# A change to a kernel

A Trainium2 kernel in raw Bass for eight cores. Each change is traced through the code before it is run; then its result is given, and at the end why.

## The inputs

The reference program's inputs, by name, type and shape, before any split over the cores:

~~~text
L0_attn_x: float32 [8, 2048, 1024]
L0_attn_Wq: float32 [1024, 1024]
L0_attn_Wk: float32 [1024, 1024]
L0_attn_Wv: float32 [1024, 1024]
L0_attn_Wo: float32 [1024, 1024]
L0_ffn_cn_w1: float32 [1024, 1024]
L0_ffn_cn_b1: float32 [1024]
L0_ffn_cn_w2: float32 [1024, 512]
L0_ffn_cn_b2: float32 [512]
L0_ffn_cn_w3: float32 [512, 256]
L0_ffn_cn_b3: float32 [256]
L0_ffn_cn_w4: float32 [256, 1]
L0_ffn_cn_b4: float32 [1]
L0_ffn_gc_w1: float32 [1024, 512]
L0_ffn_gc_b1: float32 [512]
L0_ffn_gc_w2: float32 [512, 256]
L0_ffn_gc_b2: float32 [256]
L0_ffn_gc_w3: float32 [256, 1]
L0_ffn_gc_b3: float32 [1]
L0_ffn_adaptive_range: float32 [1]
~~~

## The kernel

This version passes the check below. Parts that the changes do not touch are left out, as marked.

~~~python
import numpy as np
import concourse.bass as bass
import concourse.mybir as mybir
from concourse.bass_utils import run_bass_kernel_spmd
from contextlib import ExitStack
F32 = mybir.dt.float32
F16 = mybir.dt.float16
AF = mybir.ActivationFunctionType
ALU = mybir.AluOpType
AX = mybir.AxisListType
S = 2048
D = 1024
NCH = 8
NTT = 16
NKT = 16
QT = 512
NQT = 4
FT = 256
NF = S // FT
NCY = 3 * NF
NG = NCH * NQT
BATCHES = [3, 3, 3, 3, 2, 2]
LN_EPS = 1e-5
ATT_EPS = 1e-6
FILL = [[(0, 2), (2, 3), (3, 9)], [(9, 11), (11, 12), (12, 18)], [(18, 21), (21, 24), (24, 24)]]
KV = [1, 5, 10]
def build_nc():
    nc = bass.Bass("TRN2", target_bir_lowering=False)
    x_h = nc.dram_tensor("x", [S, D], F32, kind="ExternalInput")
    wqT = nc.dram_tensor("wqT", [D, D], F32, kind="ExternalInput")
    wkT = nc.dram_tensor("wkT", [D, D], F32, kind="ExternalInput")
    wvT = nc.dram_tensor("wvT", [D, D], F32, kind="ExternalInput")
    woT = nc.dram_tensor("woT", [D, D], F32, kind="ExternalInput")
    w1_h = nc.dram_tensor("w1", [D, D], F32, kind="ExternalInput")
    w2_h = nc.dram_tensor("w2", [D, 512], F32, kind="ExternalInput")
    w3_h = nc.dram_tensor("w3", [512, 256], F32, kind="ExternalInput")
    gw1_h = nc.dram_tensor("gw1", [D, 512], F32, kind="ExternalInput")
    gw2_h = nc.dram_tensor("gw2", [512, 256], F32, kind="ExternalInput")
    ident_s = nc.dram_tensor("ident", [128, 128], F32, kind="ExternalInput")
    bias_s = nc.dram_tensor("bias", [128, 20], F32, kind="ExternalInput")
    sc3_s = nc.dram_tensor("sc3", [1, 3], F32, kind="ExternalInput")
    w4gc_s = nc.dram_tensor("w4gc", [128, 4], F32, kind="ExternalInput")
    out_h = nc.dram_tensor("out", [S, D], F32, kind="ExternalOutput")
    qk_d = nc.dram_tensor("qk_d", [2 * NCH, 128, 2 * S], F16, kind="Internal")
    v_d = nc.dram_tensor("v_d", [S, D], F32, kind="Internal")
    with ExitStack() as ctx:
        def sbt(name, shape, dt=F32):
            return ctx.enter_context(nc.sbuf_tensor(name, shape, dt))
        def sem(name):
            return ctx.enter_context(nc.semaphore(name))
        A = sbt("slotA", [128, 16384])
        B = sbt("slotB", [128, 16384])
        C = sbt("slotC", [128, 16384])
# ... lines 54 to 56 left out
        wblk = [sbt("wblk0", [128, 1024]), sbt("wblk1", [128, 1024])]
        co = sbt("co", [128, 6 * FT])
        ident = sbt("identb", [128, 128])
        bias = sbt("biasb", [128, 20])
        sc3 = sbt("sc3b", [128, 3])
        w4gc = sbt("w4gcb", [128, 4])
        onesk = sbt("onesk", [128, 64])
        small = sbt("small", [128, 240])
        ps = [ctx.enter_context(nc.psum_tensor(f"sc{i}", [128, 1024], F32)) for i in range(3)]
        acc_b = ctx.enter_context(nc.psum_tensor("accp", [128, 512], F32))
        den_b = ctx.enter_context(nc.psum_tensor("denp", [128, 512], F32))
        bank = [ps[i // 2][:, (i % 2) * 512:(i % 2) * 512 + 512] for i in range(6)]
        bank += [acc_b[:, :], den_b[:, :]]
        th, ka, kb, km, al, be = (co[:, i * FT:(i + 1) * FT] for i in range(6))
        x_in = [sem(f"x_in{r}") for r in range(8)]
        const_in = sem("const_in")
# ... lines 73 to 75 left out
        gw_in = sem("gw_in")
        gw2_in = sem("gw2_in")
        wv_in = [sem(f"wv_in{i}") for i in range(4)]
        blk_in = [sem("blk_in0"), sem("blk_in1")]
        wo_in = [sem("wo_in0"), sem("wo_in1")]
        qkv_in = [sem("qkv_in0"), sem("qkv_in1")]
        v_st = [sem(f"v_st{r}") for r in range(4)]
        qk_st = [sem("qk_st0"), sem("qk_st1")]
        xre_in = [sem("xre_in0"), sem("xre_in1")]
        out_st = [sem("out_st0"), sem("out_st1")]
        ms_done = sem("ms_done")
        bn_done = sem("bn_done")
        ag_done = sem("ag_done")
        lnv = sem("lnv")
        std_done = sem("std_done")
        xnt_done = sem("xnt_done")
        axn_done = sem("axn_done")
        xtp_done = sem("xtp_done")
        xhi_done = sem("xhi_done")
        xlo_done = sem("xlo_done")
        gmm_done = sem("gmm_done")
        gact_done = sem("gact_done")
        gcoef_done = sem("gcoef_done")
        mtmp_done = sem("mtmp_done")
        mspl_done = sem("mspl_done")
        w2s_done = sem("w2s_done")
        rep_done = sem("rep_done")
        s1t_done = sem("s1t_done")
        s1_done = sem("s1_done")
        a_done = sem("a_done")
        p1c_done = sem("p1c_done")
        uv_done = sem("uv_done")
        mixt_done = sem("mixt_done")
        mix_done = sem("mix_done")
        ge_done = sem("ge_done")
        sp_done = sem("sp_done")
        c2_done = sem("c2_done")
        c3_done = sem("c3_done")
        c4_done = sem("c4_done")
        th_done = sem("th_done")
        kv_done = sem("kv_done")
        abt_done = sem("abt_done")
        ab_done = sem("ab_done")
        fin_done = sem("fin_done")
        wvh_done = sem("wvh_done")
        wvl_done = sem("wvl_done")
        vprj_done = sem("vprj_done")
        va_done = sem("va_done")
        wbh_done = sem("wbh_done")
        wbl_done = sem("wbl_done")
        prj_done = sem("prj_done")
        qkhi_done = sem("qkhi_done")
        qklo_done = sem("qklo_done")
        wos_done = sem("wos_done")
        sc_done = sem("sc_done")
        sig_done = sem("sig_done")
        av_done = sem("av_done")
        asum_done = sem("asum_done")
        raw_done = sem("raw_done")
        den_done = sem("den_done")
        rcp_done = sem("rcp_done")
        nrm_done = sem("nrm_done")
        ahi_done = sem("ahi_done")
        alo_done = sem("alo_done")
        wo_done = sem("wo_done")
        res_done = sem("res_done")
        tw_done = sem("tw_done")
        oadd_done = sem("oadd_done")
        block = ctx.enter_context(nc.Block())
        xn_hi = A16[:, 0:16384]
        xn_lo = A16[:, 16384:32768]
# ... lines 147 to 165 left out
        v_uv = [B[:, r * 4096 + 2048: r * 4096 + 4096] for r in range(2)]
        g1_hl = [B16[:, 16384:18432], B16[:, 18432:20480]]
        g2_hl = [B16[:, 20480:21504], B16[:, 21504:22528]]
        s1_hl = [B16[:, 22528:23552], B16[:, 23552:24576]]
        g3_hl = [B16[:, 24576:25088], B16[:, 25088:25600]]
        w3_hl = [B16[:, 25600:26624], B16[:, 26624:27648]]
        gring = [B[:, 13824 + r * 512: 14336 + r * 512] for r in range(3)]
        w4_hl = [B16[:, 30720:30976], B16[:, 30976:31232]]
        p1sb = [B[:, 15872:16128], B[:, 16128:16384]]
# ... lines 175 to 192 left out
        recip = co[:, 512:1024]
        cnb1, cnb2, cnb3 = bias[:, 0:8], bias[:, 8:12], bias[:, 12:14]
        gb1, gb2 = bias[:, 14:18], bias[:, 18:20]
        rstd, nmr = small[:, 0:16], small[:, 16:32]
        ab = small[:, 32:64]
# ... lines 198 to 206 left out
        def sums_upto(i):
            return (i // NKT) * 15 + max(i % NKT, 1)
        def x_tile(t):
            return bass.AP(x_h, t * 128 * 1024, [[1024, 128], [1, 1024]])
        def rows(src, kc, n):
            return bass.AP(src, kc * 128 * n, [[n, 128], [1, n]])
        def chunks(src, nk, n):
            return bass.AP(src, 0, [[n, 128], [128 * n, nk], [1, n]])
        def v_cols(i):
            return bass.AP(wvT, (i % 2) * 512 * D + (i // 2) * 512, [[D, 128], [128 * D, 4], [1, 512]])
        def qk_rows(n):
            return bass.AP(qk_d, n * 128 * 2 * S, [[2 * S, 128], [1, 2 * S]])
        def v_pair(pair):
            return bass.AP(v_d, pair * 128, [[D, 128], [128 * D, NKT], [1, 128]])
        def pair_cols(src, pair):
            return bass.AP(src, pair * 128, [[D, 128], [128 * D, 8], [1, 128]])
        def two(a):
            return a.unsqueeze(1).broadcast_to([128, 2, FT])
        def as2(a):
            return a.rearrange("p (c t) -> p c t", c=2)
        @block.sync
        def _(sp):
# ... lines 229 to 235 left out
            for t in range(4, 8):
                sp.dma_start(x_sb[t], x_tile(t)).then_inc(x_in[t], 16)
            sp.dma_start(bias[:, :], bias_s.ap()).then_inc(const_in, 16)
            sp.dma_start(sc3[:, :], bass.AP(sc3_s, 0, [[0, 128], [1, 3]])).then_inc(const_in, 16)
            sp.dma_start(w4gc[:, :], w4gc_s.ap()).then_inc(const_in, 16)
# ... lines 241 to 266 left out
            for n in range(2 * NCH):
# ... lines 268 to 279 left out
                sp.wait_ge(qklo_done, 4 * (n + 1))
                sp.dma_start(qk_rows(n), qkst[n % 2]).then_inc(qk_st[n % 2], 16)
            for r in range(4):
                sp.wait_ge(v_st[r], 16 * 8)
            for r in range(2):
                sp.wait_ge(qk_st[r], 16 * 8)
            sp.wait_ge(a_done, 24 * NF)
            for pair in range(NCH):
# ... lines 288 to 312 left out
        def _(pool):
            pool.wait_ge(xnt_done, 2)
            pool.tensor_tensor(axn, xnt[0], xnt[1], ALU.add).then_inc(axn_done, 1)
            for t in range(2, NTT):
                pool.wait_ge(xnt_done, t + 1)
                pool.wait_ge(axn_done, t - 1)
                pool.tensor_tensor(axn, axn, xnt[t % 2], ALU.add).then_inc(axn_done, 1)
        @block.tensor
        def _(pe):
            def transposes(t):
                pe.wait_ge(xnt_done, t + 1)
                if t >= 2:
                    pe.wait_ge(xlo_done, t - 1)
                for c in range(NCH):
                    tp = pe.transpose(ps[t % 2][:, c * 128:(c + 1) * 128],
                                      xnt[t % 2][:, c * 128:(c + 1) * 128], ident[:, :])
                tp.then_inc(xtp_done, 1)
            def values(h, t):
# ... lines 331 to 337 left out
                for kc in range(NCH):
                    if kc % 4 == 0 and t == 0:
                        pe.wait_ge(wvl_done, 2 * h + kc // 4 + 1)
                    ks = slice(kc * 512, (kc + 1) * 512)
# ... lines 342 to 346 left out
            def queries_keys(n):
                whi, wlo = w16[n % 3]
                pe.wait_ge(wbl_done, n + 1)
                for qt in range(NQT):
# ... lines 351 to 362 left out
                    mm.then_inc(prj_done, 1)
            def layer1(f, lo, hi):
                for u in range(lo, hi):
                    oc, m = u // 3, u % 3
                    b = bank[u % 4][:, 0:FT]
                    if f == 0 and u < 4:
                        pe.wait_ge(qklo_done, 8 * NCH - 4 + u + 1)
                    else:
                        v = 24 * f + u - 4
                        if v % 3 == 0:
                            pe.wait_ge(p1c_done, v // 3 + 1)
                        else:
                            pe.wait_ge(uv_done, 2 * (v // 3) + v % 3)
                    if u == 0:
                        pe.wait_ge(s1_done, 2 * (f + 1))
                    if f == 0:
                        pe.wait_ge(mspl_done, 24)
                    for kc in range(4):
                        if m == 0:
                            rh = s1_hl[0][:, kc * FT:(kc + 1) * FT]
                            rl = s1_hl[1][:, kc * FT:(kc + 1) * FT]
                        else:
                            c = kc + 4 if m == 1 else kc
                            rh = xhv[:, c, f * FT:(f + 1) * FT]
                            rl = xlv[:, c, f * FT:(f + 1) * FT]
                        wh = m_hi[m][kc][:, oc * 128:(oc + 1) * 128]
                        wl = m_lo[m][kc][:, oc * 128:(oc + 1) * 128]
                        pe.matmul(b, wh, rh, start=(kc == 0), stop=False)
                        pe.matmul(b, wh, rl, start=False, stop=False)
                        mm = pe.matmul(b, wl, rh, start=False, stop=(kc == 3))
                    mm.then_inc(a_done, 1)
# ... lines 394 to 414 left out
                for kc in range(8):
                    mm = pe.matmul(bank[7][:, oc:oc + 1],
                                   gw1_sb[:, kc * 512 + oc * 128: kc * 512 + (oc + 1) * 128],
                                   gcin[:, kc:kc + 1], start=(kc == 0), stop=(kc == 7))
            mm.then_inc(gmm_done, 1)
            queries_keys(2)
            pe.wait_ge(gact_done, 5)
            pe.wait_ge(gw2_in, 16)
            for oc in range(2):
                for kc in range(4):
                    mm = pe.matmul(bank[6][:, oc:oc + 1],
                                   gw2_sb[:, kc * 256 + oc * 128: kc * 256 + (oc + 1) * 128],
                                   gch1[:, kc:kc + 1], start=(kc == 0), stop=(kc == 3))
            mm.then_inc(gmm_done, 1)
            queries_keys(3)
            pe.wait_ge(gact_done, 7)
            pe.wait_ge(rep_done, 6)
            for kc in range(2):
                mm = pe.matmul(bank[7][:, 0:1], w3g_rep[:, kc * 128:(kc + 1) * 128],
                               gch2[:, kc:kc + 1], start=(kc == 0), stop=(kc == 1))
            mm.then_inc(gmm_done, 1)
            for n in range(4, 2 * NCH):
                queries_keys(n)
            layer1(0, 0, 24)
            for f in range(NF):
                for c in range(3):
                    cy = 3 * f + c
                    if cy == 0:
                        pe.wait_ge(gact_done, 8)
                        pe.wait_ge(w2s_done, 6)
                    else:
                        pe.wait_ge(th_done, cy)
                        if c == 1 and f > 0:
                            pe.wait_ge(ab_done, f)
                    for kc in range(8):
                        pe.wait_ge(sp_done, 14 * cy + 2 * (kc // 2) + 2)
                        rh = g1_hl[0][:, kc * FT:(kc + 1) * FT]
                        rl = g1_hl[1][:, kc * FT:(kc + 1) * FT]
                        for oc in range(4):
                            o = kc * 512 + oc * 128
                            b = bank[4 + oc][:, 0:FT]
                            pe.matmul(b, w2_hl[0][:, o:o + 128], rh, start=(kc == 0), stop=False)
                            pe.matmul(b, w2_hl[0][:, o:o + 128], rl, start=False, stop=False)
                            mm = pe.matmul(b, w2_hl[1][:, o:o + 128], rh, start=False, stop=(kc == 7))
                            if kc == 7:
                                mm.then_inc(c2_done, 1)
                    if f + 1 < NF:
                        layer1(f + 1, *FILL[c][0])
                    for kc in range(4):
                        pe.wait_ge(sp_done, 14 * cy + 8 + 2 * (kc // 2) + 2)
                        rh = g2_hl[0][:, kc * FT:(kc + 1) * FT]
                        rl = g2_hl[1][:, kc * FT:(kc + 1) * FT]
                        for oc in range(2):
                            o = kc * 256 + oc * 128
                            b = bank[4 + oc][:, 0:FT]
                            pe.matmul(b, w3_hl[0][:, o:o + 128], rh, start=(kc == 0), stop=False)
                            pe.matmul(b, w3_hl[0][:, o:o + 128], rl, start=False, stop=False)
                            mm = pe.matmul(b, w3_hl[1][:, o:o + 128], rh, start=False, stop=(kc == 3))
                            if kc == 3:
                                mm.then_inc(c3_done, 1)
                    if c == 0 and f > 0:
                        pe.wait_ge(kv_done, 10 * f)
                        for h in range(2):
                            hs = slice(h * 128, (h + 1) * 128)
                            pe.matmul(bank[7][:, 2 * h:2 * h + 1], km[0:1, hs], one[0:1, :],
                                      start=True, stop=True)
                            mm = pe.matmul(bank[7][:, 2 * h + 1:2 * h + 2], ka[0:1, hs], one[0:1, :],
                                           start=True, stop=True)
                        mm.then_inc(abt_done, 1)
                    if f + 1 < NF:
                        layer1(f + 1, *FILL[c][1])
                    pe.wait_ge(sp_done, 14 * (cy + 1))
                    for kc in range(2):
                        rh = g3_hl[0][:, kc * FT:(kc + 1) * FT]
                        rl = g3_hl[1][:, kc * FT:(kc + 1) * FT]
                        ws = slice(kc * 128, (kc + 1) * 128)
                        pe.matmul(bank[6][:, 0:FT], w4_hl[0][:, ws], rh, start=(kc == 0), stop=False)
                        pe.matmul(bank[6][:, 0:FT], w4_hl[0][:, ws], rl, start=False, stop=False)
                        mm = pe.matmul(bank[6][:, 0:FT], w4_hl[1][:, ws], rh, start=False, stop=(kc == 1))
                    mm.then_inc(c4_done, 1)
                    if f + 1 < NF:
                        layer1(f + 1, *FILL[c][2])
            def score_step(i):
                kt, qc, pair = i % NKT, (i // NKT) % NQT, i // 64
                q, k = q_hl[pair % 2], k_hl[pair % 2]
                b = ps[i % 3]
                if i % 64 == 0:
                    pe.wait_ge(qkv_in[pair % 2], 48 * (pair // 2 + 1))
                if i >= 3:
                    pe.wait_ge(sig_done, i - 2)
                kh, kl = slice(kt * 128, (kt + 1) * 128), slice(S + kt * 128, S + (kt + 1) * 128)
                qh, ql = slice(qc * QT, (qc + 1) * QT), slice(S + qc * QT, S + (qc + 1) * QT)
                pe.matmul(b[:, 0:512], k[0:64, kh], q[0:64, qh], start=True, stop=False)
                pe.matmul(b[:, 512:1024], k[64:128, kh], q[64:128, qh], start=True, stop=False)
                pe.matmul(b[:, 0:512], k[0:64, kl], q[0:64, qh], start=False, stop=False)
                pe.matmul(b[:, 512:1024], k[64:128, kl], q[64:128, qh], start=False, stop=False)
                pe.matmul(b[:, 0:512], k[0:64, kh], q[0:64, ql], start=False, stop=True)
                pe.matmul(b[:, 512:1024], k[64:128, kh], q[64:128, ql],
                          start=False, stop=True).then_inc(sc_done, 1)
            def value_step(i):
                kt, n, pair = i % NKT, i // NKT, i // 64
                v, w = v_sb[pair % 2], sig[i % 6]
                pe.wait_ge(sig_done, i + 1)
                if kt == 0 and n > 0:
                    pe.wait_ge(raw_done, n)
                pe.matmul(acc_b[0:64, :], v[:, kt * 128: kt * 128 + 64], w[:, 0:512],
                          start=(kt == 0), stop=(kt == NKT - 1))
                pe.matmul(acc_b[64:128, :], v[:, kt * 128 + 64: kt * 128 + 128], w[:, 512:1024],
                          start=(kt == 0), stop=(kt == NKT - 1)).then_inc(av_done, 1)
            def denominators(n):
                pe.wait_ge(asum_done, 15 * (n + 1))
                if n > 0:
                    pe.wait_ge(rcp_done, n)
                else:
                    pe.wait_ge(ab_done, NF)
                pe.matmul(den_b[0:64, :], onesk[:, :], asum[n % 2][:, 0:512], start=True, stop=True)
                pe.matmul(den_b[64:128, :], onesk[:, :], asum[n % 2][:, 512:1024],
                          start=True, stop=True).then_inc(den_done, 1)
            pe.wait_ge(th_done, NCY)
            behind = range(0)
            for n in range(NG):
                i = n * NKT
                for b, size in enumerate(BATCHES):
                    for r in range(size):
                        score_step(i + r)
                    if n == 0 and b == 0:
                        pe.wait_ge(kv_done, 10 * NF)
                        for h in range(2):
# ... lines 543 to 548 left out
                    for step in behind:
                        value_step(step)
                    if n > 0 and b == 1:
                        denominators(n - 1)
                    behind = range(i, i + size)
# ... lines 554 to 576 left out
        def _(dve):
# ... lines 578 to 580 left out
            def stats(t):
                g, r = t // 4, t % 4
                dve.wait_ge(x_in[t % 8], 16 * (t // 8 + 1))
                for h in range(2):
                    dve.bn_stats(bnst[:, r * 12 + h * 6: r * 12 + h * 6 + 6],
                                 x_sb[t % 8][:, h * 512:(h + 1) * 512]).then_inc(bn_done, 1)
                dve.wait_ge(bn_done, 2 * (t + 1))
                if g > 0 and r == 0:
                    dve.wait_ge(lnv, 7 * g)
                dve.bn_aggr(mv[:, 2 * r:2 * r + 2], bnst[:, r * 12:(r + 1) * 12]).then_inc(ag_done, 1)
# ... lines 591 to 607 left out
            def low_half(t):
                ts_ = slice(t * 128, (t + 1) * 128)
                dve.wait_ge(xhi_done, t + 1)
                dve.tensor_tensor(xlv[:, :, ts_], ps[t % 2].ap().rearrange("p (c t) -> p c t", c=NCH),
                                  xhv[:, :, ts_], ALU.subtract).then_inc(xlo_done, 1)
            def value_weights(i):
                h, ks = i // 2, slice((i % 2) * 2048, (i % 2 + 1) * 2048)
                dve.wait_ge(wvh_done, i + 1)
                dve.tensor_tensor(wv_lo[h][:, ks], wv_st[h][:, ks], wv_hi[h][:, ks],
                                  ALU.subtract).then_inc(wvl_done, 1)
# ... lines 618 to 638 left out
            def low_weights(n):
                dve.wait_ge(wbh_done, n + 1)
                dve.tensor_tensor(w16[n % 3][1], wblk[n % 2][:, :], w16[n % 3][0],
                                  ALU.subtract).then_inc(wbl_done, 1)
            def low_results(g):
                n, o = g // 4, (g % 4) * QT
                st = qkst[n % 2]
                dve.wait_ge(qkhi_done, g + 1)
                dve.tensor_tensor(st[:, S + o: S + o + QT], bank[g % 4], st[:, o:o + QT],
                                  ALU.subtract).then_inc(qklo_done, 1)
            def combine(j):
# ... lines 650 to 652 left out
                if j == 0:
                    dve.wait_ge(vprj_done, 2 * NTT)
                    dve.wait_ge(w2s_done, 2)
                    dve.wait_ge(gmm_done, 1)
                else:
                    dve.wait_ge(mspl_done, 6 * j)
                dve.tensor_copy(m_hi[0][j], wa).then_inc(mspl_done, 1)
                dve.tensor_tensor(mtmp, wc, wa, ALU.subtract if first else ALU.add).then_inc(mtmp_done, 1)
                dve.wait_ge(mspl_done, 6 * j + 1)
                dve.tensor_tensor(m_lo[0][j], wa, m_hi[0][j], ALU.subtract).then_inc(mspl_done, 1)
                dve.wait_ge(mspl_done, 6 * j + 2)
                dve.wait_ge(mtmp_done, 2 * j + 1)
                if first:
                    dve.scalar_tensor_tensor(wa, wa, -1.0, wc, ALU.mult,
                                             ALU.subtract).then_inc(mtmp_done, 1)
                else:
                    dve.tensor_tensor(wa, wc, wa, ALU.subtract).then_inc(mtmp_done, 1)
                for m, src in ((1, mtmp), (2, wa)):
                    if m == 2:
                        dve.wait_ge(mtmp_done, 2 * j + 2)
                    dve.tensor_copy(m_hi[m][j], src).then_inc(mspl_done, 1)
                    dve.wait_ge(mspl_done, 6 * j + 2 * m + 1)
                    dve.tensor_tensor(m_lo[m][j], src, m_hi[m][j], ALU.subtract).then_inc(mspl_done, 1)
            def net_tables():
                dve.wait_ge(const_in, 64)
                dve.wait_ge(gmm_done, 2)
                for kc in range(2):
                    dve.tensor_copy(w3g_rep[:, kc * 128:(kc + 1) * 128],
                                    w4gc[:, 2 + kc:3 + kc].broadcast_to([128, 128])).then_inc(rep_done, 1)
                dve.tensor_scalar(b4h, sc3[:, 0:1], 0.5, None, ALU.mult).then_inc(rep_done, 1)
                dve.tensor_scalar(gb3h, sc3[:, 1:2], 0.5, None, ALU.mult).then_inc(rep_done, 1)
                dve.tensor_scalar(coef_a, sc3[:, 2:3], 0.3, None, ALU.mult).then_inc(rep_done, 1)
                dve.tensor_scalar(coef_t, sc3[:, 2:3], 0.7, None, ALU.mult).then_inc(rep_done, 1)
            def late_weights():
                dve.wait_ge(w3_in, 16)
                dve.wait_ge(prj_done, 8 * NCH)
                dve.wait_ge(qk_st[0], 16 * NCH)
                dve.tensor_copy(w3_hl[0], w3_st).then_inc(w2s_done, 1)
                dve.wait_ge(w2s_done, 3)
# ... lines 692 to 698 left out
            def sums(f):
                fs = slice(f * FT, (f + 1) * FT)
                if f == 0:
                    dve.wait_ge(xlo_done, NTT)
                    dve.wait_ge(wbl_done, 2 * NCH)
                    dve.wait_ge(prj_done, 8 * NCH - 4)
                else:
                    dve.wait_ge(s1_done, 2 * f)
                    if f > 1:
                        dve.wait_ge(mixt_done, 12 * (f - 1))
                for h in range(2):
                    src = xhv if h == 0 else xlv
                    t4 = wblk[h].ap().rearrange("p (c t) -> p c t", c=4)
                    dve.tensor_tensor(t4[:, 0:2, :], src[:, 0:2, fs], src[:, 4:6, fs],
                                      ALU.add).then_inc(s1t_done, 1)
                    dve.tensor_tensor(t4[:, 2:4, :], src[:, 2:4, fs], src[:, 6:8, fs],
                                      ALU.subtract).then_inc(s1t_done, 1)
                dve.wait_ge(s1t_done, 5 * f + 4)
                dve.tensor_tensor(wblk[0][:, :], wblk[0][:, :], wblk[1][:, :],
                                  ALU.add).then_inc(s1t_done, 1)
                dve.wait_ge(s1t_done, 5 * f + 5)
                if f > 0:
                    dve.wait_ge(a_done, 24 * (f - 1) + 22)
                dve.tensor_copy(s1_hl[0], wblk[0][:, :]).then_inc(s1_done, 1)
                dve.wait_ge(s1_done, 2 * f + 1)
                dve.tensor_tensor(s1_hl[1], wblk[0][:, :], s1_hl[0],
                                  ALU.subtract).then_inc(s1_done, 1)
            def adds(f, lo, hi):
                for u in range(lo, hi):
                    oc, m = u // 3, u % 3
                    if m == 0:
                        continue
                    k = 8 * f + oc
                    dve.wait_ge(p1c_done, k + 1)
                    dve.wait_ge(a_done, 24 * f + u + 1)
                    dst = (u_sb if m == 1 else v_uv)[f % 2][:, oc * FT:(oc + 1) * FT]
                    if u == 1 and f == 0:
                        dve.wait_ge(mspl_done, 24)
                    if u == 1 and f == 1:
                        dve.wait_ge(gmm_done, 4)
                        dve.wait_ge(w2s_done, 4)
                    dve.tensor_tensor(dst, bank[u % 4][:, 0:FT], p1sb[k % 2],
                                      ALU.add).then_inc(uv_done, 1)
            def split(pc, dst, o):
                cy, k = pc // 7, pc % 7
                dve.wait_ge(ge_done, 14 * cy + 2 * (k + 1))
                if cy > 0:
                    if k < 4:
                        dve.wait_ge(c2_done, 4 * cy)
                    elif k < 6:
                        dve.wait_ge(c3_done, 2 * cy)
                    else:
                        dve.wait_ge(c4_done, cy)
                dve.tensor_copy(dst[0][:, o:o + 512], gring[pc % 3]).then_inc(sp_done, 1)
                dve.wait_ge(sp_done, 2 * pc + 1)
                dve.tensor_tensor(dst[1][:, o:o + 512], gring[pc % 3], dst[0][:, o:o + 512],
                                  ALU.subtract).then_inc(sp_done, 1)
            def mix(f, c, q):
                pc = 7 * (3 * f + c) + q
                u = as2(u_sb[f % 2][:, q * 512:(q + 1) * 512])
                v = as2(v_uv[f % 2][:, q * 512:(q + 1) * 512])
                dst = as2(gring[pc % 3])
                n = 12 * f + (q if c == 1 else 4 + 2 * q)
                dve.wait_ge(sp_done, 2 * (pc - 2) if q > 2 else 2 * (pc - q))
                if q == 0:
                    dve.wait_ge(kv_done, 10 * f + KV[c - 1])
                    dve.wait_ge(uv_done, 16 * (f + 1))
                if c == 1:
                    dve.tensor_tensor(dst, v, two(ka), ALU.mult).then_inc(mixt_done, 1)
                    dve.wait_ge(mixt_done, n + 1)
                    dve.tensor_tensor(dst, dst, u, ALU.add).then_inc(mix_done, 1)
                else:
                    tmp = as2(wblk[0][:, 0:512])
                    if q > 0:
                        dve.wait_ge(mix_done, 8 * f + 4 + q)
                    else:
                        dve.wait_ge(s1_done, 2 * min(f + 2, NF))
                    dve.tensor_tensor(dst, v, two(be), ALU.mult).then_inc(mixt_done, 1)
                    dve.tensor_tensor(tmp, u, two(al), ALU.mult).then_inc(mixt_done, 1)
                    dve.wait_ge(mixt_done, n + 2)
                    dve.tensor_tensor(dst, dst, tmp, ALU.add).then_inc(mix_done, 1)
            def couple(f, c):
                k = 10 * f + ([0] + KV)[c]
                dve.wait_ge(th_done, 3 * f + c + 1)
                if f == 0 and c == 0:
                    dve.wait_ge(gcoef_done, 2)
                if c == 0:
                    if f > 0:
                        dve.wait_ge(abt_done, f)
                    dve.tensor_scalar(ka, th, coef_a, coef_b, ALU.mult,
                                      ALU.add).then_inc(kv_done, 1)
                elif c == 1:
                    dve.tensor_scalar(kb, th, coef_a, coef_b, ALU.mult,
                                      ALU.add).then_inc(kv_done, 1)
                    dve.wait_ge(kv_done, k + 1)
                    dve.tensor_tensor(km, ka, kb, ALU.mult).then_inc(kv_done, 1)
                    dve.tensor_tensor(be, ka, kb, ALU.add).then_inc(kv_done, 1)
                    dve.wait_ge(kv_done, k + 2)
                    dve.tensor_scalar(al, km, -1.0, 1.0, ALU.mult,
                                      ALU.add).then_inc(kv_done, 1)
                else:
                    dve.tensor_scalar(kb, th, coef_a, coef_b, ALU.mult,
                                      ALU.add).then_inc(kv_done, 1)
# ... lines 802 to 811 left out
            for n in range(2 * NCH):
                for qt in range(NQT):
                    if n == 2 * NCH - 1 and qt == 1:
                        sums(0)
                    low_results(4 * n + qt)
                    if qt == 0 and n + 2 < 2 * NCH:
                        low_weights(n + 2)
                if n in (1, 2, 3, 4):
# ... lines 820 to 828 left out
            dve.tensor_scalar(coef_b, coef_b, 0.1, None, ALU.add).then_inc(gcoef_done, 1)
            dve.wait_ge(qk_st[1], 16 * NCH)
            for q in range(4):
                split(q, g1_hl, q * 512)
            sums(1)
            for f in range(NF):
                for c in range(3):
                    pc = 7 * (3 * f + c)
                    more = f + 1 < NF
                    split(pc + 4, g2_hl, 0)
                    split(pc + 5, g2_hl, 512)
                    if more:
                        adds(f + 1, *FILL[c][0])
                    split(pc + 6, g3_hl, 0)
                    if more:
                        adds(f + 1, *FILL[c][1])
                    if c < 2:
                        lo, hi = FILL[c][2]
                        couple(f, c)
                        mix(f, c + 1, 0)
                        mix(f, c + 1, 1)
                        if more:
                            adds(f + 1, lo, (lo + hi) // 2)
                        split(pc + 7, g1_hl, 0)
                        mix(f, c + 1, 2)
                        split(pc + 8, g1_hl, 512)
                        if more:
                            adds(f + 1, (lo + hi) // 2, hi)
                        mix(f, c + 1, 3)
                        split(pc + 9, g1_hl, 1024)
                        split(pc + 10, g1_hl, 1536)
                    else:
                        if more:
                            for q in range(4):
                                split(pc + 7 + q, g1_hl, q * 512)
                        couple(f, c)
                        if f + 2 < NF:
                            sums(f + 2)
            def scale_tables():
                dve.wait_ge(ab_done, NF)
                dve.tensor_tensor(s_x, abv[:, :, 0], rstd, ALU.mult).then_inc(fin_done, 1)
                dve.tensor_tensor(s_t, abv[:, :, 1], rstd, ALU.mult).then_inc(fin_done, 1)
                dve.tensor_tensor(b_p, abv[:, :, 0], abv[:, :, 1], ALU.add).then_inc(fin_done, 1)
                dve.tensor_tensor(b_m, abv[:, :, 0], abv[:, :, 1], ALU.subtract).then_inc(fin_done, 1)
                dve.wait_ge(fin_done, 4)
                dve.tensor_scalar(s_x, s_x, 1.0, None, ALU.add).then_inc(fin_done, 1)
                dve.tensor_scalar(s_tn, s_t, -1.0, None, ALU.mult).then_inc(fin_done, 1)
                dve.tensor_tensor(b_p, b_p, nmr, ALU.mult).then_inc(fin_done, 1)
                dve.tensor_tensor(b_m, b_m, nmr, ALU.mult).then_inc(fin_done, 1)
            def split_wo(kc):
                ks = slice(kc * 1024, (kc + 1) * 1024)
                dve.wait_ge(wo_in[kc % 2], 16 * (kc // 2 + 1))
                dve.tensor_copy(wo_hi[:, ks], xre[kc % 2]).then_inc(wos_done, 1)
                dve.wait_ge(wos_done, 2 * kc + 1)
                dve.tensor_tensor(wo_lo[:, ks], xre[kc % 2], wo_hi[:, ks],
                                  ALU.subtract).then_inc(wos_done, 1)
            def normalise(n):
                dve.wait_ge(den_done, n + 1)
                dve.reciprocal(recip, den_b[:, :]).then_inc(rcp_done, 1)
                dve.wait_ge(rcp_done, n + 1)
                dve.wait_ge(raw_done, n + 1)
                dve.tensor_tensor(recip, raw, recip, ALU.mult).then_inc(nrm_done, 1)
                o = (n // NQT) * S + (n % NQT) * QT
                dve.wait_ge(nrm_done, n + 1)
                dve.tensor_copy(at_hi[:, o:o + QT], recip).then_inc(ahi_done, 1)
                dve.wait_ge(ahi_done, n + 1)
                dve.tensor_tensor(at_lo[:, o:o + QT], recip, at_hi[:, o:o + QT],
                                  ALU.subtract).then_inc(alo_done, 1)
            for n in range(NG):
                acc = asum[n % 2]
                for kt in range(1, NKT):
                    i = n * NKT + kt
                    dve.wait_ge(sig_done, i + 1)
                    if kt == 1:
                        if n > 1:
                            dve.wait_ge(den_done, n - 1)
                        dve.scalar_tensor_tensor(acc, sig[(i - 1) % 6], ATT_EPS / 128.0, sig[i % 6],
                                                 ALU.add, ALU.add).then_inc(asum_done, 1)
                    else:
                        dve.wait_ge(asum_done, n * 15 + kt - 1)
                        dve.tensor_tensor(acc, acc, sig[i % 6], ALU.add).then_inc(asum_done, 1)
                    if kt == 3 and n > 0:
                        normalise(n - 1)
                if n == 0:
# ... lines 913 to 916 left out
            for t in range(NTT):
                r = t % 2
                dve.wait_ge(res_done, 2 * (t + 1))
                for k, (dst, src, s) in enumerate(((0, 2, s_t), (3, 1, s_t), (1, 3, s_tn), (2, 0, s_tn))):
                    dve.scalar_tensor_tensor(rest[r][:, dst * 256:(dst + 1) * 256],
                                             xre[r][:, src * 256:(src + 1) * 256], s[:, t:t + 1],
                                             rest[r][:, dst * 256:(dst + 1) * 256],
                                             ALU.mult, ALU.add).then_inc(tw_done, 1)
                dve.wait_ge(tw_done, 4 * (t + 1))
# ... lines 926 to 930 left out
        def _(act):
            def normal(t):
                act.wait_ge(x_in[t % 8], 16 * (t // 8 + 1))
                act.wait_ge(lnv, 7 * (t // 4 + 1))
                if t >= 2:
                    act.wait_ge(xtp_done, t - 1)
                    act.wait_ge(axn_done, max(t - 2, 1))
                act.activation(xnt[t % 2], x_sb[t % 8], AF.Identity, bias=nmr[:, t:t + 1],
                               scale=rstd[:, t:t + 1]).then_inc(xnt_done, 1)
            def high_half(t):
                ts_ = slice(t * 128, (t + 1) * 128)
                act.wait_ge(xtp_done, t + 1)
                act.copy(xhv[:, :, ts_],
                         ps[t % 2].ap().rearrange("p (c t) -> p c t", c=NCH)).then_inc(xhi_done, 1)
            def deviations(g):
                act.wait_ge(lnv, 7 * g + 1)
                act.activation(std, ve, AF.Sqrt).then_inc(std_done, 1)
            def value_weights(i):
                h, ks = i // 2, slice((i % 2) * 2048, (i % 2 + 1) * 2048)
                act.wait_ge(wv_in[i], 16)
                act.copy(wv_hi[h][:, ks], wv_st[h][:, ks]).then_inc(wvh_done, 1)
            def values_out(i):
                act.wait_ge(vprj_done, i + 1)
                if i >= 4:
                    act.wait_ge(v_st[i % 4], 16 * (i // 4))
                act.copy(vst[i % 4], bank[4 + i % 4]).then_inc(va_done, 1)
            def high_weights(n):
                act.wait_ge(blk_in[n % 2], 16 * (n // 2 + 1))
                if n >= 3:
                    act.wait_ge(prj_done, 4 * (n - 2))
                act.copy(w16[n % 3][0], wblk[n % 2][:, :]).then_inc(wbh_done, 1)
            def high_results(g):
                n, o = g // 4, (g % 4) * QT
                act.wait_ge(prj_done, g + 1)
                if g % 4 == 0:
                    if n >= 2:
                        act.wait_ge(qk_st[n % 2], 16 * (n // 2))
                    elif n == 0:
                        for r in range(4):
                            act.wait_ge(v_st[r], 16 * 8)
                act.copy(qkst[n % 2][:, o:o + QT], bank[g % 4]).then_inc(qkhi_done, 1)
# ... lines 972 to 976 left out
            value_weights(1)
            for t in range(NTT):
                if t + 2 < NTT:
                    if t % 4 == 2:
                        deviations((t + 2) // 4)
                    normal(t + 2)
                if t + 1 < NTT:
                    high_half(t + 1)
                if t in (10, 11):
                    value_weights(t - 8)
                values_out(t)
            high_weights(0)
            for t in range(NTT):
                values_out(NTT + t)
                if t == 0:
                    high_weights(1)
            def p1_copies(f, lo, hi):
                for u in range(lo, hi):
                    if u % 3 == 0:
                        k = 8 * f + u // 3
                        act.wait_ge(a_done, 24 * f + u + 1)
                        if k >= 2:
                            act.wait_ge(uv_done, 2 * (k - 1))
                        act.copy(p1sb[k % 2], bank[u % 4][:, 0:FT]).then_inc(p1c_done, 1)
            def gelu_pair(cy, k):
                pc = 7 * cy + k
                f, c = cy // 3, cy % 3
                for e in range(2):
                    dst = gring[pc % 3][:, e * FT:(e + 1) * FT]
                    if k < 4:
                        oc = 2 * k + e
                        if c == 0:
                            act.wait_ge(uv_done, 2 * (8 * f + oc) + 1)
                            src = u_sb[f % 2][:, oc * FT:(oc + 1) * FT]
                            if pc >= 3:
                                act.wait_ge(sp_done, 2 * (pc - 2))
                        else:
                            act.wait_ge(mix_done, 8 * f + 4 * (c - 1) + k + 1)
                            src = dst
                        b = cnb1[:, oc:oc + 1]
                    elif k < 6:
                        oc = 2 * (k - 4) + e
                        act.wait_ge(c2_done, 4 * cy + oc + 1)
                        act.wait_ge(sp_done, 2 * (pc - 2))
                        src, b = bank[4 + oc][:, 0:FT], cnb2[:, oc:oc + 1]
                    else:
                        act.wait_ge(c3_done, 2 * cy + e + 1)
                        act.wait_ge(sp_done, 2 * (pc - 2))
                        src, b = bank[4 + e][:, 0:FT], cnb3[:, e:e + 1]
                    act.activation(dst, src, AF.Gelu, bias=b).then_inc(ge_done, 1)
            def ab_copy(f):
                act.wait_ge(abt_done, f + 1)
                act.copy(ab[:, 4 * f:4 * f + 4], bank[7][:, 0:4]).then_inc(ab_done, 1)
            act.wait_ge(const_in, 64)
            for n in range(2 * NCH):
                for qt in range(NQT):
                    high_results(4 * n + qt)
                    if qt == 0 and n + 2 < 2 * NCH:
                        high_weights(n + 2)
                if n == 0:
                    act.wait_ge(gmm_done, 1)
                    act.copy(gcin, bank[6][:, 0:8]).then_inc(gact_done, 1)
                elif n == 1:
                    act.wait_ge(gmm_done, 2)
                    for oc in range(4):
                        act.activation(gch1[:, oc:oc + 1], bank[7][:, oc:oc + 1], AF.Gelu,
                                       bias=gb1[:, oc:oc + 1]).then_inc(gact_done, 1)
                elif n == 2:
                    act.wait_ge(gmm_done, 3)
                    for oc in range(2):
                        act.activation(gch2[:, oc:oc + 1], bank[6][:, oc:oc + 1], AF.Gelu,
                                       bias=gb2[:, oc:oc + 1]).then_inc(gact_done, 1)
                elif n == 3:
                    act.wait_ge(gmm_done, 4)
                    act.wait_ge(rep_done, 6)
                    act.activation(thg, bank[7][:, 0:1], AF.Tanh, bias=gb3h,
                                   scale=0.5).then_inc(gact_done, 1)
            act.wait_ge(qk_st[0], 16 * NCH)
            p1_copies(0, 0, 24)
            for k in range(4):
                gelu_pair(0, k)
            for f in range(NF):
                for c in range(3):
                    cy = 3 * f + c
                    more = f + 1 < NF
                    gelu_pair(cy, 4)
                    gelu_pair(cy, 5)
                    if more:
                        p1_copies(f + 1, *FILL[c][0])
                    gelu_pair(cy, 6)
                    if c == 0 and f > 0:
                        ab_copy(f - 1)
                    if more:
                        p1_copies(f + 1, *FILL[c][1])
                    if c == 2 and more:
                        for k in range(4):
                            gelu_pair(cy + 1, k)
                    act.wait_ge(c4_done, cy + 1)
                    if cy > 0:
                        act.wait_ge(kv_done, 10 * ((cy - 1) // 3) + KV[(cy - 1) % 3])
                    act.activation(th, bank[6][:, 0:FT], AF.Tanh, bias=b4h,
                                   scale=0.5).then_inc(th_done, 1)
                    if c < 2:
                        lo, hi = FILL[c][2]
                        if more:
                            p1_copies(f + 1, lo, (lo + hi) // 2)
                        gelu_pair(cy + 1, 0)
                        gelu_pair(cy + 1, 1)
                        if more:
                            p1_copies(f + 1, (lo + hi) // 2, hi)
                        gelu_pair(cy + 1, 2)
                        gelu_pair(cy + 1, 3)
            for i in range(NG * NKT):
                act.wait_ge(sc_done, i + 1)
                if i >= 6:
# ... lines 1092 to 1094 left out
                if i == BATCHES[0] - 1:
                    ab_copy(NF - 1)
                elif i % NKT == BATCHES[0] - 1:
                    n = i // NKT - 1
                    act.wait_ge(av_done, NKT * (n + 1))
# ... lines 1100 to 1106 left out
            for t in range(NTT):
# ... lines 1108 to 1113 left out
                act.activation(rv[:, 0:4:3, :], xv[:, 0:4:3, :], AF.Identity,
                               bias=b_p[:, t:t + 1], scale=s_x[:, t:t + 1]).then_inc(res_done, 1)
                act.activation(rv[:, 1:3, :], xv[:, 1:3, :], AF.Identity,
                               bias=b_m[:, t:t + 1], scale=s_x[:, t:t + 1]).then_inc(res_done, 1)
    return nc
_NC_CACHE = {}
def _get_nc():
    if "nc" not in _NC_CACHE:
        _NC_CACHE["nc"] = build_nc()
    return _NC_CACHE["nc"]
def _prep_shared(inputs):
    f32 = np.float32
    def g(k):
        return np.asarray(inputs[k], dtype=f32)
    def cols(k, n):
        return np.ascontiguousarray(g(k).reshape(n, 128).T)
    return {
# ... lines 1131 to 1139 left out
        "ident": np.eye(128, dtype=f32),
        "bias": np.concatenate([cols("L0_ffn_cn_b1", 8), cols("L0_ffn_cn_b2", 4),
                                cols("L0_ffn_cn_b3", 2), cols("L0_ffn_gc_b1", 4),
                                cols("L0_ffn_gc_b2", 2)], axis=1),
# ... lines 1144 to 1148 left out
def kernel(**inputs):
    x = np.asarray(inputs["L0_attn_x"], dtype=np.float32)
    shared = _prep_shared(inputs)
    in_maps = []
    for i in range(8):
        m = dict(shared)
        m["x"] = np.ascontiguousarray(x[i])
        in_maps.append(m)
    nc = _get_nc()
    res = run_bass_kernel_spmd(nc, in_maps, core_ids=list(range(8)))
    return np.stack([np.asarray(res.results[i]["out"]) for i in range(8)], axis=0)
~~~

## The check

Each version is built for the chip and then run in the instruction-level simulator with its race detector on. The run must end, and the outputs must be finite and agree with the reference within bounds. A version can fail by a data race, a semaphore race, a deadlock, NaN or inf, wrong values, a read of memory that it has not written, or a refusal by the build. The simulator fills memory that was never written with NaN and refuses most reads of bytes that still belong to an earlier tile.

## Change 1, to the kernel above

~~~diff
--- before.py
+++ after.py
@@ -108,6 +108,7 @@
         mixt_done = sem("mixt_done")
         mix_done = sem("mix_done")
         ge_done = sem("ge_done")
+        gh_done = sem("gh_done")
         sp_done = sem("sp_done")
         c2_done = sem("c2_done")
         c3_done = sem("c3_done")
@@ -447,7 +448,7 @@
                         if c == 1 and f > 0:
                             pe.wait_ge(ab_done, f)
                     for kc in range(8):
-                        pe.wait_ge(sp_done, 14 * cy + 2 * (kc // 2) + 2)
+                        pe.wait_ge(sp_done, 7 * cy + kc // 2 + 1)
                         rh = g1_hl[0][:, kc * FT:(kc + 1) * FT]
                         rl = g1_hl[1][:, kc * FT:(kc + 1) * FT]
                         for oc in range(4):
@@ -461,7 +462,7 @@
                     if f + 1 < NF:
                         layer1(f + 1, *FILL[c][0])
                     for kc in range(4):
-                        pe.wait_ge(sp_done, 14 * cy + 8 + 2 * (kc // 2) + 2)
+                        pe.wait_ge(sp_done, 7 * cy + 4 + kc // 2 + 1)
                         rh = g2_hl[0][:, kc * FT:(kc + 1) * FT]
                         rl = g2_hl[1][:, kc * FT:(kc + 1) * FT]
                         for oc in range(2):
@@ -483,7 +484,7 @@
                         mm.then_inc(abt_done, 1)
                     if f + 1 < NF:
                         layer1(f + 1, *FILL[c][1])
-                    pe.wait_ge(sp_done, 14 * (cy + 1))
+                    pe.wait_ge(sp_done, 7 * (cy + 1))
                     for kc in range(2):
                         rh = g3_hl[0][:, kc * FT:(kc + 1) * FT]
                         rl = g3_hl[1][:, kc * FT:(kc + 1) * FT]
@@ -742,15 +743,6 @@
             def split(pc, dst, o):
                 cy, k = pc // 7, pc % 7
                 dve.wait_ge(ge_done, 14 * cy + 2 * (k + 1))
-                if cy > 0:
-                    if k < 4:
-                        dve.wait_ge(c2_done, 4 * cy)
-                    elif k < 6:
-                        dve.wait_ge(c3_done, 2 * cy)
-                    else:
-                        dve.wait_ge(c4_done, cy)
-                dve.tensor_copy(dst[0][:, o:o + 512], gring[pc % 3]).then_inc(sp_done, 1)
-                dve.wait_ge(sp_done, 2 * pc + 1)
                 dve.tensor_tensor(dst[1][:, o:o + 512], gring[pc % 3], dst[0][:, o:o + 512],
                                   ALU.subtract).then_inc(sp_done, 1)
             def mix(f, c, q):
@@ -759,7 +751,7 @@
                 v = as2(v_uv[f % 2][:, q * 512:(q + 1) * 512])
                 dst = as2(gring[pc % 3])
                 n = 12 * f + (q if c == 1 else 4 + 2 * q)
-                dve.wait_ge(sp_done, 2 * (pc - 2) if q > 2 else 2 * (pc - q))
+                dve.wait_ge(sp_done, pc - 2 if q > 2 else pc - q)
                 if q == 0:
                     dve.wait_ge(kv_done, 10 * f + KV[c - 1])
                     dve.wait_ge(uv_done, 16 * (f + 1))
@@ -1009,7 +1001,7 @@
                             act.wait_ge(uv_done, 2 * (8 * f + oc) + 1)
                             src = u_sb[f % 2][:, oc * FT:(oc + 1) * FT]
                             if pc >= 3:
-                                act.wait_ge(sp_done, 2 * (pc - 2))
+                                act.wait_ge(sp_done, pc - 2)
                         else:
                             act.wait_ge(mix_done, 8 * f + 4 * (c - 1) + k + 1)
                             src = dst
@@ -1017,12 +1009,26 @@
                     elif k < 6:
                         oc = 2 * (k - 4) + e
                         act.wait_ge(c2_done, 4 * cy + oc + 1)
-                        act.wait_ge(sp_done, 2 * (pc - 2))
+                        act.wait_ge(sp_done, pc - 2)
                         src, b = bank[4 + oc][:, 0:FT], cnb2[:, oc:oc + 1]
                     else:
                         act.wait_ge(c3_done, 2 * cy + e + 1)
-                        act.wait_ge(sp_done, 2 * (pc - 2))
+                        act.wait_ge(sp_done, pc - 2)
                         src, b = bank[4 + e][:, 0:FT], cnb3[:, e:e + 1]
+                    if k < 4:
+                        hi, o = g1_hl[0], (2 * k + e) * FT
+                    elif k < 6:
+                        hi, o = g2_hl[0], (2 * (k - 4) + e) * FT
+                    else:
+                        hi, o = g3_hl[0], e * FT
+                    if cy > 0 and e == 0:
+                        if k < 4:
+                            act.wait_ge(c2_done, 4 * cy)
+                        elif k < 6:
+                            act.wait_ge(c3_done, 2 * cy)
+                        else:
+                            act.wait_ge(c4_done, cy)
+                    act.activation(hi[:, o:o + FT], src, AF.Gelu, bias=b).then_inc(gh_done, 1)
                     act.activation(dst, src, AF.Gelu, bias=b).then_inc(ge_done, 1)
             def ab_copy(f):
                 act.wait_ge(abt_done, f + 1)
@@ -1053,6 +1059,7 @@
                                    scale=0.5).then_inc(gact_done, 1)
             act.wait_ge(qk_st[0], 16 * NCH)
             p1_copies(0, 0, 24)
+            act.wait_ge(qk_st[1], 16 * NCH)
             for k in range(4):
                 gelu_pair(0, k)
             for f in range(NF):
~~~

### Trace

1. The hunks, in order.
- A new semaphore `gh_done`.
- Three PE waits on `sp_done` rescaled from two counts per split to one: layer 2, layer 3, layer 4.
- `split` loses its c2/c3/c4 waits, its `tensor_copy` into `dst[0]` and the wait `2 * pc + 1`. One subtract into `dst[1]` stays.
- `mix` waits on `sp_done` rescaled.
- `gelu_pair` waits rescaled. A second Gelu writes F16 `hi` (`g1_hl[0]`, `g2_hl[0]`, `g3_hl[0]`) with `gh_done`, after c2/c3/c4 waits at `e == 0`.
- ACT gains `act.wait_ge(qk_st[1], 16 * NCH)` before its first gelu.

2. Counts of `sp_done`. Each split now gives 1, and splits run in order of pc.
- Cycle 0: layer 2 at kc=0,1 waits 1 (split 0), and at kc=6,7 waits 4. Layer 3 waits 5, 6. Layer 4 waits 7.
- Cycle 11: 77+1 to 77+4, then 82, 83, then 84.
- Cycle 23, the last: 162..165, 166, 167, 168 = 7·24, the total number of splits.

All equal the old values halved, so each still names the same split.

3. Ring reuse. `gring[pc % 3]` was last used by pc-3, and `sp_done >= pc - 2` means splits 0..pc-3 are done. At pc=3 it waits 1 (split 0); at pc=7 it waits 5 (split 4); at pc=167 it waits 165 (split 164). In `mix` with q=3, pc-2 likewise names split pc-3. For q=0..2, `pc - q` is 7·cycle, all splits of the earlier cycle, which include pc-3. The slots stay protected.

4. Who writes `hi` before the split reads it? ACT issues gh(e=0), ge(e=0), gh(e=1), ge(e=1). `split` waits `ge_done` at 14·cy+2(k+1), met by the second ge. Does that cover both gh writes? The skill's PSUM page calls the ScalarE queue strict FIFO and says engine-attached updates fire on completion. The printed code already needs same-engine completions in sequence: in `couple`, km and be both raise `kv_done`, and the wait `k + 2` is meant for km alone. So gh has finished before its following ge counts, and DVE reads finished data. PE follows by ge → split → `sp_done`.

5. Offsets. k=0: e=0 writes 0:256, e=1 writes 256:512, and split 0 reads `dst[0][:, 0:512]`. k=3: 1536:1792 and 1792:2048, split offset 1536. k=4: `g2_hl[0]` 0:512; k=5: 512:1024. k=6: `g3_hl[0]` 0:512. They match the calls `split(pc + 4, g2_hl, 0)`, `split(pc + 5, g2_hl, 512)`, `split(pc + 6, g3_hl, 0)`. The widths are 2048, 1024 and 512 columns, so nothing runs past an end.

6. Could ACT overwrite `hi` while PE still reads the earlier cycle? For cy=1, k=0 it waits `c2_done` 4, meaning four kc=7 matmuls, the last readers of `g1_hl`. k=4 waits `c3_done` 2; k=6 waits `c4_done` 1. They stand at `e == 0` only, but e=1 is later on the same queue. The removed DVE waits guarded `dst[1]` also: DVE waits for ge, which ACT issued after the same waits, so `lo` inherits the order.

7. Do the moved waits hang ACT? At `gelu_pair(cy + 1, 0)` the wait is `c2_done` 4(cy+1). PE reaches those increments after split 3 of cycle cy, and none depends on a later ACT item. For c=2, gelus of the next cycle come before `th`. There k=3 needs split 7(cy+1), which DVE issues in its c=2 branch before `couple`. `c3_done` 2cy and `c4_done` cy belong to an earlier cycle whose `th` ACT already issued. No cycle.

8. First use of `g1_hl[0]`, B16 16384:18432. DVE used to wait `qk_st[1]` 128 before writing it; ACT now waits that itself. The store of n=15 needs `qklo_done` 64, whose high halves ACT issued earlier, so this wait ends. PE's projections precede layer 1, and `p1_copies(0, 0, 24)` waits for `a_done`, so PE's projection reads are over by then. Could `late_weights` still be reading `w3_st` in that range? Its place is left out; `adds` waits `w2s_done` 4 only for f=1, which points at the f=1 half of the u/v storage rather than at `g1_hl`. For g2 and g3, PE's layer 2 waits `w2s_done` 6 first, ahead of ACT's `c2_done`.

9. PSUM and u reads. gh reads bank 4+oc under the same c2/c3 waits as ge. PE rewrites banks 4 and 5 in layer 3 after `sp_done` 7cy+5, hence after ge and the earlier gh of k=4. Bank 6 is rewritten after 7cy+7, bank 7 after the layer 3 loop. For c=0, `u_sb` is read under `uv_done` 2(8f+oc)+1 at e=0 and e=1. gh stands after that wait, so it is covered.

10. The in-place case, c>0, k<4: `src = dst`. gh reads `gring`, then ge reads and overwrites the same bytes with no wait between. Does the first Gelu get altered input? Both are on ScalarE's FIFO and stream at one element per cycle, so gh's reads are likely all ahead of ge's reads and its writes. The skill warns of stale same-engine read-after-write; this is write-after-read. The kernel elsewhere waits in such a place on DVE (`mix` on `tmp`), which leaves a residual doubt about how strictly the detector treats it. The two outputs, `hi` and `gring`, do not overlap, so ge needs nothing from gh's write.

11. Legality and values. ScalarE writing F16 to SBUF already occurs in `act.copy(w16[n % 3][0], ...)`. Gelu is the same function with the same bias, so `hi` is the F16 rounding of the fp32 Gelu, and `lo` is its remainder as before. `gh_done` is raised 336 times, like `ge_done`, and no one waits on it. One more semaphore stays under the 256 on the core, of which some are reserved.

12. Forecast. The riskiest access is the unwaited overwrite of `gring` by the second Gelu after the first reads it. The new `hi` write is closed by `dve.wait_ge(ge_done, 14 * cy + 2 * (k + 1))`, by the moved c2/c3/c4 waits from cycle 1 on, and by `act.wait_ge(qk_st[1], 16 * NCH)` for the first write into `g1_hl[0]`. A pass is expected; a race report on step 10 is the main alternative.

Verdict before the run: it passes the check (chance of passing: 82 in 100).

### Result

The version passed the check. It also gave the right result on a Trainium2 chip.

## Why change 1 passed

A near version failed with a data race:

~~~text
RaceCondition: Single-core race (core 0)
WRITE(slotB) without proper synchronization with prior op READ(slotB) that updates qk_st1 to 128, but this WRITE only waited on qk_st1 >= 112. The prior op is SDMA packets on HWDGE queue of SP (qSPDynamicHW) engines 0,1,2,3,4,5,6,7,8,9,10,11,12,13,14,15 (#99 on engine 0).
Prior Instruction I-220 :  SP DMACopy out=[dt.float16@qk_d_set+7864320:[[4096, 128], [1, 4096]]] in=[dt.float16@slotB_set+16384:[[32768, 128], [1, 4096]]] queue=qSPDynamicHW mode=Copy oob_is_err=True cce_op=AluOpType.bypass single_packet=False ant_dge_precooked=True  update:S[qk_st1]+=16
[cut]
~~~

From that version to this one:

~~~diff
--- before.py
+++ after.py
@@ -1060,4 +1060,5 @@
             act.wait_ge(qk_st[0], 16 * NCH)
             p1_copies(0, 0, 24)
+            act.wait_ge(qk_st[1], 16 * NCH)
             for k in range(4):
                 gelu_pair(0, k)
~~~

The high half of the Gelu output is now written by ACT instead of DVE, so the first write into `g1_hl[0]` changes engine. The wait that guarded it, `dve.wait_ge(qk_st[1], 16 * NCH)`, still stands but holds DVE only.

The near version's message shows what those bytes were. The SP copy reads slotB as float16 from 16384, 4096 columns per partition, exactly `g1_hl`'s two halves. Its target offset 7864320 is 15·128·4096, the store of n = 15, and it brings `qk_st1` to 128.

ACT's earlier wait, `act.wait_ge(qk_st[n % 2], 16 * (n // 2))`, reaches only 16·7 = 112 at n = 15, the value the message prints. The write is likely the first `act.activation(hi[:, o:o + FT], src, AF.Gelu, bias=b)`; the part of the message shown does not name its instruction. The added `act.wait_ge(qk_st[1], 16 * NCH)` asks for 128 before `gelu_pair(0, k)`.

The rule comes from the message: the write must be ordered after the store's own completion, a wait at 112 being too low. The DMA page agrees that only the full count shows the transfer finished.

Later rewrites are held by the moved `c2_done`, `c3_done` and `c4_done` waits. This version also ran right on the chip; no chip run of the near version is shown.

The trace in hindsight. The forecast was right. Step 8 decided it: it saw that ACT "now waits that itself" for 128 on `qk_st[1]`. Step 12 nevertheless named the `gring` overwrite as the riskiest access.

Step 3 is false in "at pc=7 it waits 5 (split 4)". pc = 7 is cycle 1, c = 1, k = 0, so `gelu_pair` waits on `mix_done`, and `mix` with q = 0 waits `sp_done` 7. The slot is still protected.

Step 8 rested on left-out lines for `late_weights` and guessed from `adds`. That `g1_hl` shares the stored bytes also lay in left-out lines; the message shows it.

The pass settles step 10's doubt for these two instructions only: the in-place second Gelu was not reported.

To carry over. When a buffer's first write moves to another engine, check that this engine waits for the full completion count of any DMA still reading those bytes, itself or through a signal that another engine issued after that wait; the wait left on the old engine does not by itself hold it.
